# A change to a kernel

A Trainium2 kernel in raw Bass. Each change is traced through the code before it is run; then its result is given, and at the end why.

## The inputs

The reference program's inputs, by name, type and shape:

~~~text
x: float32 [64, 256, 512]
ctx_1024: float32 [64, 256, 512]
g_xattn: float32 [1]
g_ffn: float32 [1]
L0_xattn_Wq: float32 [512, 512]
L0_xattn_bq: float32 [512]
L0_xattn_Wk: float32 [512, 512]
L0_xattn_bk: float32 [512]
L0_xattn_Wv: float32 [512, 512]
L0_xattn_bv: float32 [512]
L0_xattn_Wo: float32 [512, 512]
L0_xattn_bo: float32 [512]
L0_ffn_W_r: float32 [512, 512]
L0_ffn_W_k: float32 [512, 512]
L0_ffn_W_v: float32 [512, 512]
L0_ffn_mu_r: float32 [512]
L0_ffn_mu_k: float32 [512]
~~~

## The kernel

This version passes the check below. Parts that the changes do not touch are left out, as marked.

~~~python
import math
from contextlib import ExitStack
import concourse.bass as bass
from concourse import mybir
P = 128
BANK = 512
EPS = 1e-5
DMA_INC = 16
ALU = mybir.AluOpType
ACT = mybir.ActivationFunctionType
AX = mybir.AxisListType
F32 = mybir.dt.float32
# ... lines 13 to 15 left out
def attention_pass(nc, psum, w_hi, w_lo, eye_sb, minus_half, mix_weights, x, ctx_t, g, wq_t, bq, wk_t, bk, wv_t, bv,
                   wo_t, bo, eye, parts_dram, x1):
    B, S, D = x.shape
    C = D // P
    HD = 32
    H = D // HD
# ... lines 22 to 26 left out
    KROWS = 3 * HD
    MROW = KROWS
    SROWS = KROWS + 2
    SHIFT = 12 * math.log(2.0) / SCALE
    PAIRS = C // 2
    HP = H // PAIRS
    STACK = DMA_INC * 3
    HG = 2
    G = H // HG
    assert S == 2 * P and T == 2 and D == BANK and C == 4
    with ExitStack() as scope:
        def sb(name, shape, dt):
            return scope.enter_context(nc.sbuf_tensor(name, shape, dt))
        def sem(name):
            return scope.enter_context(nc.semaphore(name))
# ... lines 42 to 45 left out
        k_stack_odd = sb("k_stack1", [P, H, S], F32R)
        q_stack_odd = sb("q_stack1", [P, H, S], F32R)
        mix_raw = over(("mix_k", "mix_r", "mix_v"))
# ... lines 49 to 53 left out
        q_stack = [sb("q_stack0", [P, H, S], F32R), q_stack_odd]
        k_stack = [sb("k_stack0", [P, H, S], F32R), k_stack_odd]
# ... lines 56 to 58 left out
        gate = sb("gate_a", [P, 1], F32)
        out_bias = sb("out_bias", [P, D], F32)
        x_sb = [sb(f"x_sb{j}", [P, D], F32) for j in range(T)]
        stats = sb("stats_a", [P, T, 6], F32)
        mean_var = sb("mean_var_a", [P, T, 2], F32)
        var_eps = sb("var_eps_a", [P, T], F32)
        rstd = sb("rstd_a", [P, T], F32)
        ctx_raw = sb("ctx_raw", [P, C, S], F32)
        v_sb = [sb(f"v_sb{i}", [P, T, H, VW], BF16) for i in range(2)]
        row_max = sb("row_max", [P, H, T], F32)
        max_row = sb("max_row", [H * T, 2, P], F32R)
        probs = sb("probs", [P, T, S], F32)
        probs_hi = [sb(f"probs_hi{i}", [P, T, S], F16) for i in range(2)]
        probs_lo = [sb(f"probs_lo{i}", [P, T, S], F16) for i in range(2)]
        inv_sum = sb("inv_sum", [P, HG, T], F32)
        o_sum = sb("o_sum", [P, HG, T, HD], F32)
        o_first = [sb(f"o_first{i}", [P, T, HC, HD], F32) for i in range(2)]
        o_rest = [sb(f"o_rest{c}", [P, T, HC, HD], F32) for c in range(1, C)]
        o_hi = [sb(f"o_hi{j}", [P, C, P], F32R) for j in range(T)]
        o_lo = [sb(f"o_lo{j}", [P, C, P], F32R) for j in range(T)]
        res = [sb(f"res{j}", [P, D], F32) for j in range(T)]
        ones_row = o_rest[0][0:1, 0, :, :].rearrange("p h d -> p (h d)")
        acc = psum[0:2]
        s_bank = psum[2:4]
# ... lines 83 to 88 stand in the diff
        w_hi_ready = {n: sem(f"w{n}_hi_ready") for n in "qkvo"}
        w_lo_ready = {n: sem(f"w{n}_lo_ready") for n in "qkvo"}
        gate_ready = sem("gate_ready_a")
        gated = sem("gated_a")
        bias_psum = sem("bias_psum")
        bias_ready = sem("bias_ready")
        mix_in = {n: sem(f"f{n}_in") for n in "rkv"}
        mix_small_in = sem("mix_small_in")
        mix_hi_ready = {n: sem(f"f{n}_hi_ready") for n in "rkv"}
        mix_ready = sem("mix_ready")
        mix_gate_ready = sem("mix_gate_ready")
        mix_gated = sem("mix_gated")
        x_in = [sem(f"x_in{j}") for j in range(T)]
        ln_step = sem("ln_step")
        rstd_ready = sem("rstd_ready")
        xn_ready = sem("xn_ready")
        xt_psum = sem("xt_psum")
        xt_hi = sem("xt_hi")
        xt_lo = sem("xt_lo")
        ctx_in = sem("ctx_in")
        ctx_hi_ready = sem("ctx_hi_ready")
        ctx_lo_ready = sem("ctx_lo_ready")
        k_psum = sem("k_psum")
        k_hi_ready = sem("k_hi_ready")
# ... lines 113 to 118 left out
        k_stacked = [sem(f"k_stacked{i}") for i in range(PAIRS)]
        q_stacked = [sem(f"q_stacked{i}") for i in range(PAIRS)]
        v_psum = sem("v_psum")
        v1_ready = sem("v1_ready")
        v_rest = sem("v_rest")
        v2_ready = sem("v2_ready")
        v_ready = sem("v_ready")
        s_psum = sem("s_psum")
        max_ready = sem("max_ready")
        max_psum = sem("max_psum")
        max_copied = sem("max_copied")
        max_stacked = sem("max_stacked")
        st_psum = sem("st_psum")
        probs_ready = sem("probs_ready")
        probs_lo_ready = sem("probs_lo_ready")
        pv_psum = sem("pv_psum")
        pv_read = sem("pv_read")
        o_ready = sem("o_ready")
        ot_psum = sem("ot_psum")
        ot_hi = sem("ot_hi")
        ot_lo = sem("ot_lo")
        o_psum = sem("o_psum")
        res_in = [sem(f"res_in{j}") for j in range(T)]
        res_biased = sem("res_biased")
# ... lines 143 to 149 stand in the diff
        def run(eng, step):
            for s in range(-1, FIRST_STEADY):
                step(s, s)
            with eng.Fori(0, (LAST_STEADY - FIRST_STEADY) // 2) as i:
                for j in range(2):
                    step(2 * i + (FIRST_STEADY + j), FIRST_STEADY + j)
            for s in range(LAST_STEADY, B + 4):
                step(s, s)
        def has(n):
            return 0 <= n < B
        def chunks(w):
            return w.rearrange("(c p) n -> p c n", p=P)
        def split_hi(n, raw, done):
            nc.scalar.activation(w_hi[n][:, :, :], raw[:, :, :], ACT.Copy).then_inc(done, 1)
# ... lines 164 to 171 stand in the diff
        @block.sync
        def _(sp):
            def save(b, n, pair, which, ready, saved):
                sp.wait_ge(ready, 2 * b + pair + 1)
                cs = slice(2 * pair, 2 * pair + 2)
                dst = parts_dram[which, n % 2, :, :, :].rearrange("(c p) a t -> p c (a t)", p=P)
                sp.dma_start(dst[:, cs, :], parts[:, cs, :, :].rearrange("p c a t -> p c (a t)").bitcast(F32)).then_inc(saved[pair], DMA_INC)
            def stack(b, n, pair, which, dst, order, saved, stacked):
                if n == 1 and pair == 0:
                    sp.wait_ge(w_lo_ready["qo"[which]], 1)
                sp.wait_ge(saved[pair], DMA_INC * (b + 1))
                hs = slice(HP * pair, HP * pair + HP)
                for i, part in enumerate(order):
                    src = parts_dram[which, n % 2, :, part, :].rearrange("(h p) t -> p h t", p=HD)
                    sp.dma_start(dst[n % 2][HD * i:HD * i + HD, hs, :].bitcast(F32), src[:, hs, :])\
                        .then_inc(stacked[pair], DMA_INC)
            def stack_k(b, n, pair, through):
                if n >= 2 and not through:
                    sp.wait_ge(st_psum, H * (b - 2) + (pair + 1) * HP)
                stack(b, n, pair, 0, k_stack, (0, 1, 0), k_saved, k_stacked)
            def stack_q(b, n, pair):
                stack(b, n, pair, 1, q_stack, (0, 0, 1), q_saved, q_stacked)
            def store(b, j):
                sp.wait_ge(x1_ready, 2 * b + j + 1)
                sp.dma_start(x1[b, j * P:(j + 1) * P, :], res[j][:, :]).then_inc(x1_out[j], DMA_INC)
            def step(s, n):
# ... lines 198 to 230 left out
                if n == B:
# ... lines 232 to 239 left out
            def load_mix_weights():
                for dst, src in mix_weights["small"]:
                    sp.dma_start(dst[:, :], src).then_inc(mix_small_in, DMA_INC)
                sp.wait_ge(q_psum, 2 * B)
                sp.dma_start(mix_raw["mix_k"][:, :, :], chunks(mix_weights["k"])).then_inc(mix_in["k"], DMA_INC)
                for pair in range(PAIRS):
                    sp.wait_ge(q_saved[pair], DMA_INC * B)
                sp.dma_start(mix_raw["mix_r"][:, :, :], chunks(mix_weights["r"])).then_inc(mix_in["r"], DMA_INC)
                sp.wait_ge(v_psum, 2 * B)
                sp.dma_start(mix_raw["mix_v"][:, :, :], chunks(mix_weights["v"])).then_inc(mix_in["v"], DMA_INC)
            run(sp, step)
            for j in range(T):
                sp.wait_ge(x1_out[j], DMA_INC * B)
        @block.gpsimd
        def _(pool):
            def probs_rest(b, n, u):
                pool.wait_ge(probs_ready, H * b + u + 1)
                nc.gpsimd.tensor_tensor(probs_lo[u % 2][:, :, :], probs[:, :, :], probs_hi[u % 2][:, :, :],
                                        ALU.subtract).then_inc(probs_lo_ready, 1)
            def context_lo(b, n, half):
                pool.wait_ge(ctx_hi_ready, 2 * b + half + 1)
                cs = slice(half * C // 2, (half + 1) * C // 2)
                nc.gpsimd.tensor_tensor(ctx_lo[n % 2][:, cs, :], ctx_raw[:, cs, :],
                                        ctx_hi[n % 2][:, cs, :].bitcast(F32), ALU.subtract).then_inc(ctx_lo_ready, 1)
            def bias(b, n, j):
                if n == 0 and j == 0:
                    pool.wait_ge(bias_ready, 2)
# ... lines 267 to 274 stand in the diff
                    if k in (10, 14) and has(n - 3):
                        bias(s - 3, n - 3, (k - 10) // 4)
                    if k == 13 and has(n + 1):
                        if n == -1:
                            pool.wait_ge(consts, 1)
                        pool.wait_ge(ln_step, 5 * (s + 2))
                        nc.gpsimd.tensor_tensor(rstd[:, :], var_eps[:, :], minus_half[:, 0:T], ALU.pow)\
                            .then_inc(rstd_ready, 1)
            run(pool, step)
        @block.scalar
        def _(act):
            def exp_hi(b, n, u):
                act.wait_ge(st_psum, H * b + u + 1)
                if n > 0 or u >= 2:
                    act.wait_ge(pv_psum, H * b + u - 1)
                nc.scalar.activation(probs_hi[u % 2][:, :, :].rearrange("p a t -> p (a t)"), st_bank[u % 2][:, :],
                                     ACT.Exp, scale=SCALE)
            def exp(b, n, u):
                if n > 0 or u > 0:
                    act.wait_ge(probs_lo_ready, H * b + u)
                nc.scalar.activation(probs[:, :, :].rearrange("p a t -> p (a t)"), st_bank[u % 2][:, :],
                                     ACT.Exp, scale=SCALE).then_inc(probs_ready, 1)
            def transposed_hi(b, n, j):
# ... lines 298 to 316 left out
            def values_1(b, n, j):
                act.wait_ge(v_psum, 2 * b + j + 1)
                if n >= 2:
                    act.wait_ge(pv_psum, H * (b - 1))
                nc.scalar.activation(value_part(n, j, 0), acc[j][:, :].rearrange("p (h d) -> p h d", h=H),
                                     ACT.Copy).then_inc(v1_ready, 1)
            def values_2(b, n, j):
                act.wait_ge(v_rest, 2 * b + j + 1)
                nc.scalar.activation(value_part(n, j, 1), res[j][:, :].rearrange("p (h d) -> p h d", h=H),
                                     ACT.Copy).then_inc(v2_ready, 1)
            def output_hi(b, n, j):
                act.wait_ge(ot_psum, 2 * b + j + 1)
                if n > 0:
                    act.wait_ge(o_psum, 2 * b + j - 1)
                nc.scalar.activation(o_hi[j][:, :, :], acc[1 - j][:, :].rearrange("p (c t) -> p c t", c=C),
                                     ACT.Copy).then_inc(ot_hi, 1)
            def step(s, n):
                for k in range(H):
                    if k in (2, 4) and has(n):
                        projected_hi(s, n, k // 2 - 1, bk_sb, acc[k // 2 - 1], k_psum, k_hi_ready)
                    if k in (6, 8) and has(n - 1):
                        values_1(s - 1, n - 1, (k - 6) // 2)
                    if k in (10, 12) and has(n):
                        i = (k - 10) // 2
                        projected_hi(s, n, i, bq_sb, acc[i], q_psum, q_hi_ready)
                    if has(n - 2):
                        exp_hi(s - 2, n - 2, k)
                    if k in (1, 3) and has(n):
                        transposed_hi(s, n, k // 2)
                    if k in (5, 7) and has(n - 3):
                        output_hi(s - 3, n - 3, (k - 5) // 2)
                    if k in (7, 9) and has(n - 1):
# ... lines 349 to 356 stand in the diff
                        act.wait_ge(output_small_in, 3 * DMA_INC)
                        nc.scalar.activation(gate[:, :], gate[:, :], ACT.Tanh).then_inc(gate_ready, 1)
                    if n == 1 and k == 2:
                        act.wait_ge(gated, 1)
                        split_hi("o", raw["o"], w_hi_ready["o"])
                    if n == B and k == 15:
                        act.wait_ge(mix_small_in, 3 * DMA_INC)
                        mix_gate = mix_weights["gate"]
                        nc.scalar.activation(mix_gate[:, :], mix_gate[:, :], ACT.Tanh).then_inc(mix_gate_ready, 1)
                    if n == B + 2 and k in (8, 9):
                        w, at = (("k", "k"), ("r", "q"))[k - 8]
                        act.wait_ge(mix_in[w], DMA_INC)
                        split_hi(at, mix_raw["mix_" + w], mix_hi_ready[w])
                    if n == B + 2 and k == 10:
                        act.wait_ge(mix_gated, 1)
                        split_hi("v", mix_raw["mix_v"], mix_hi_ready["v"])
                    if k in (8, 11) and has(n + 1):
                        cs = slice(0, C // 2) if k == 8 else slice(C // 2, C)
                        act.wait_ge(ctx_in, DMA_INC * (s + 2))
                        if n >= 1 and k == 8:
                            act.wait_ge(v_psum, 2 * s)
                        nc.scalar.activation(ctx_hi[(n + 1) % 2][:, cs, :], ctx_raw[:, cs, :], ACT.Copy)\
                            .then_inc(ctx_hi_ready, 1)
                    if k == 13 and has(n - 1):
                        act.wait_ge(max_copied, 2 * s)
                        for i in range(2):
                            row = q_stack[(n - 1) % 2][MROW + i:MROW + i + 1, :, :]
                            act.dma_start(row.rearrange("o h (j t) -> o (h j) t", j=T).bitcast(F32),
                                          max_row[:, i, :].bitcast(F32)).then_inc(max_stacked, DMA_INC)
            run(act, step)
        @block.vector
# ... lines 388 to 396 stand in the diff
                    dve.wait_ge(w_in["o"], DMA_INC)
                    wo = raw["o"][:, :, :]
                    nc.vector.tensor_scalar(wo, wo, gate[:, 0:1], None, ALU.mult).then_inc(gated, 1)
                if k == 4:
                    dve.wait_ge(bias_psum, 1)
                    nc.vector.scalar_tensor_tensor(out=out_bias[0:1, :], in0=out_bias[0:1, :], scalar=gate[0:1, 0:1],
                                                   in1=pv_bank[0][0:1, :], op0=ALU.mult, op1=ALU.add).then_inc(bias_ready, 1)
                    dve.wait_ge(w_hi_ready["o"], 1)
                    split_lo("o", raw["o"], w_lo_ready["o"])
                if k == 8:
                    dve.wait_ge(bias_psum, 2)
                    nc.vector.tensor_copy(out_bias[:, :], pv_bank[1][:, :]).then_inc(bias_ready, 1)
            def mix_weights_ready(n, k):
                if (n, k) == (B + 1, 0):
                    dve.wait_ge(mix_small_in, 3 * DMA_INC)
                    for mu, one_minus_mu in mix_weights["mu"]:
                        nc.vector.tensor_scalar(one_minus_mu[:, :], mu[:, :], -1.0, 1.0, ALU.mult, ALU.add)\
                            .then_inc(mix_ready, 1)
                if (n, k) == (B + 2, 6):
                    dve.wait_ge(mix_gate_ready, 1)
                    dve.wait_ge(mix_in["v"], DMA_INC)
                    wv = mix_raw["mix_v"][:, :, :]
                    nc.vector.tensor_scalar(wv, wv, mix_weights["gate"][:, 0:1], 0.5, ALU.mult, ALU.mult)\
                        .then_inc(mix_gated, 1)
                if n == B + 2 and k in (8, 9, 15):
# ... lines 422 to 428 left out
            def normalise(b, n, grp):
# ... lines 430 to 432 left out
                dve.wait_ge(pv_psum, H * b + HG * (grp + 1))
# ... lines 434 to 447 left out
            def values_rest(b, n, j):
# ... lines 449 to 454 left out
                nc.vector.tensor_tensor(res[j][:, :].rearrange("p (h d) -> p h d", h=H),
                                        acc[j][:, :].rearrange("p (h d) -> p h d", h=H), part,
                                        ALU.subtract).then_inc(v_rest, 1)
            def values_3(b, n, j):
                dve.wait_ge(v2_ready, 2 * b + j + 1)
                v = v_sb[n % 2][:, j, :, :]
                nc.vector.tensor_tensor(v[:, :, 2 * HD:3 * HD], res[j][:, :].rearrange("p (h d) -> p h d", h=H),
                                        v[:, :, HD:2 * HD], ALU.subtract).then_inc(v_ready, 1)
            def transposed_lo(b, j):
                dve.wait_ge(xt_hi, 2 * b + j + 1)
                at = slice(j * P, (j + 1) * P)
                nc.vector.tensor_tensor(xn_lo[:, :, at], acc[1 - j][:, :].rearrange("p (c t) -> p c t", c=C),
                                        xn_hi[:, :, at].bitcast(F32), ALU.subtract).then_inc(xt_lo, 1)
            def projected_lo(b, pair, bias, bank, hi_ready, lo_ready):
                dve.wait_ge(hi_ready, 2 * b + pair + 1)
                for c in range(2 * pair, 2 * pair + 2):
                    at = (c % 2) * S
                    last = nc.vector.scalar_tensor_tensor(out=parts[:, c, 1, :], in0=bank[:, at:at + S],
                                                          scalar=bias[:, c:c + 1], in1=parts[:, c, 0, :].bitcast(F32),
                                                          op0=ALU.add, op1=ALU.subtract)
                last.then_inc(lo_ready, 1)
            def output_lo(b, j):
                dve.wait_ge(ot_hi, 2 * b + j + 1)
                nc.vector.tensor_tensor(o_lo[j][:, :, :], acc[1 - j][:, :].rearrange("p (c t) -> p c t", c=C),
                                        o_hi[j][:, :, :].bitcast(F32), ALU.subtract).then_inc(ot_lo, 1)
            def maximum(b, n, u):
                dve.wait_ge(s_psum, H * b + u + 1)
                if n > 0 and u == 0:
                    dve.wait_ge(max_psum, b)
                nc.vector.tensor_reduce(row_max[:, u, :], s_bank[u % 2][:, :].rearrange("p (j t) -> p j t", j=T),
                                        AX.X, ALU.max).then_inc(max_ready, 1)
            def statistics(b, n):
                if n > 0:
                    dve.wait_ge(ln_step, 5 * b)
                for j in range(T):
                    dve.wait_ge(x_in[j], DMA_INC * (b + 1))
                    nc.vector.bn_stats(stats[:, j, :], x_sb[j][:, :]).then_inc(ln_step, 1)
            def variance(b):
                for j in range(T):
                    nc.vector.bn_aggr(mean_var[:, j, :], stats[:, j, :]).then_inc(ln_step, 1)
                dve.wait_ge(ln_step, 5 * b + 2 * T)
                nc.vector.tensor_scalar(var_eps[:, :], mean_var[:, :, 1], EPS, None, ALU.add).then_inc(ln_step, 1)
            def layer_norm(b):
                dve.wait_ge(rstd_ready, b + 1)
                for j in range(T):
                    nc.vector.tensor_scalar(x_sb[j][:, :], x_sb[j][:, :], mean_var[:, j, 0:1], rstd[:, j:j + 1],
# ... lines 501 to 506 stand in the diff
                        dve.wait_ge(max_psum, s)
                        if n >= 2:
                            dve.wait_ge(max_stacked, 2 * DMA_INC * (s - 1))
                        nc.vector.tensor_scalar(max_row[:, 0, :], s_bank[0][0:H * T, 0:P], -SHIFT, None,
                                                ALU.add).then_inc(max_copied, 1)
                        dve.wait_ge(max_copied, 2 * s - 1)
                        nc.vector.scalar_tensor_tensor(out=max_row[:, 1, :], in0=s_bank[0][0:H * T, 0:P],
                                                       scalar=-SHIFT, in1=max_row[:, 0, :].bitcast(F32),
                                                       op0=ALU.add, op1=ALU.subtract).then_inc(max_copied, 1)
                    if k in (1, 3) and has(n):
                        transposed_lo(s, k // 2)
                    if k in (2, 4) and has(n):
                        i = k // 2 - 1
                        projected_lo(s, i, bk_sb, acc[i], k_hi_ready, k_lo_ready)
                    if k in (6, 8) and has(n - 1):
                        values_rest(s - 1, n - 1, (k - 6) // 2)
                    if k in (5, 7) and has(n - 3):
                        output_lo(s - 3, (k - 5) // 2)
# ... lines 525 to 531 stand in the diff
                        if n >= 0:
                            dve.wait_ge(xn_ready, 2 * (s + 1))
                    if k in (0, 2) and has(n - 3):
                        normalise(s - 3, n - 3, G - 2 + k // 2)
                    if 4 <= k and k % 2 == 0 and has(n - 2):
                        normalise(s - 2, n - 2, k // 2 - 2)
                    if k in (7, 9) and has(n - 1):
                        values_3(s - 1, n - 1, (k - 7) // 2)
                    if k == 11 and has(n + 1):
# ... lines 541 to 556 stand in the diff
                        mix_weights_ready(n, k)
                    if k == 14 and has(n - 3):
                        residual(s - 3, 0)
            run(dve, step)
            dve.wait_ge(mix_ready, 5)
# ... lines 562 to 569 stand in the diff
                    pe.wait_ge(probs_ready, H * b + u - 1)
                for t in range(T):
                    last = nc.tensor.matmul(st_bank[u % 2][:, t * S:(t + 1) * S],
                                            k_stack[n % 2][0:SROWS, u, t * P:(t + 1) * P],
                                            q_stack[n % 2][0:SROWS, u, :], start=True, stop=True)
                last.then_inc(st_psum, 1)
            def weighted(b, n, u):
                grp = u // HG
                if n == 0 and u == 0:
                    pe.wait_ge(bias_ready, 2)
                if u == 0:
                    pe.wait_ge(v_ready, 2 * b + 2)
                if u % HG == 0 and (n > 0 or grp >= 2):
                    pe.wait_ge(pv_read, 2 * (G * b + grp - 1))
                pe.wait_ge(probs_lo_ready, H * b + u + 1)
                for j in range(T):
                    at = ((u % HG) * T + j) * VW
                    out = pv_bank[grp % 2][:, at:at + VW]
                    cols = slice(j * P, (j + 1) * P)
                    for t in range(T):
                        v = v_sb[n % 2][:, t, u, :]
                        nc.tensor.matmul(out, probs_hi[u % 2][:, t, cols], v, start=(t == 0), stop=False)
                        last = nc.tensor.matmul(out, probs_lo[u % 2][:, t, cols], v, start=False, stop=(t == T - 1))
                last.then_inc(pv_psum, 1)
            def scores(b, n, u):
# ... lines 595 to 599 left out
                elif u == H // 2:
                    pe.wait_ge(k_stacked[1], STACK * (b + 1))
                    pe.wait_ge(q_stacked[1], STACK * (b + 1))
                if n > 0 or u >= 2:
                    pe.wait_ge(max_ready, H * b + u - 1)
                for j in range(T):
                    last = nc.tensor.matmul(s_bank[u % 2][:, j * S:(j + 1) * S],
                                            q_stack[n % 2][0:KROWS, u, j * P:(j + 1) * P],
                                            k_stack[n % 2][0:KROWS, u, :], start=True, stop=True)
                last.then_inc(s_psum, 1)
            def maxima(b, n):
                pe.wait_ge(max_ready, H * (b + 1))
                nc.tensor.transpose(s_bank[0][0:H * T, 0:P], row_max[:, :, :].rearrange("p h j -> p (h j)"),
# ... lines 613 to 626 left out
            def transposed_product(w, act_hi, act_lo, pair, bank, half):
                c = 2 * pair + half
                cols = slice(c * P, (c + 1) * P)
                out = bank[:, half * S:(half + 1) * S]
# ... lines 631 to 635 left out
            def keys(s, n, pair, half):
                if half == 0:
                    if pair == 0:
                        if n == 0:
                            pe.wait_ge(w_lo_ready["k"], 1)
                        pe.wait_ge(ctx_lo_ready, 2 * (s + 1))
                        if has(n - 4):
                            pe.wait_ge(x1_ready, 2 * (s - 4) + 1)
                        elif n >= 1:
                            pe.wait_ge(q_lo_ready, 2 * s - 1)
                    else:
                        pe.wait_ge(xt_lo, 2 * s + 1)
                last = transposed_product("k", ctx_hi[n % 2], ctx_lo[n % 2], pair, acc[pair], half)
                if half == 1:
                    last.then_inc(k_psum, 1)
            def queries(s, n, pair, half):
                if half == 0:
                    if pair == 0:
                        if n == 0:
                            pe.wait_ge(w_lo_ready["q"], 1)
# ... lines 656 to 664 left out
                last = transposed_product("q", xn_hi, xn_lo, pair, acc[pair], half)
                if half == 1:
                    last.then_inc(q_psum, 1)
            def token_product(w, act_hi, act_lo, bank, half, start, stop):
                for i in (2 * half, 2 * half + 1):
# ... lines 670 to 674 left out
            def values(s, n, j, half):
                if n == 1 and j == 0 and half == 0:
                    pe.wait_ge(w_lo_ready["v"], 1)
                if half == 0:
# ... lines 679 to 688 left out
                last = token_product("v", lambda i: ctx_hi[par][:, i, at], lambda i: ctx_lo[par][:, i, at],
                                     acc[j], half, True, True)
                if half == 1:
# ... lines 692 to 696 left out
                    elif has(n - 4):
                        pe.wait_ge(x1_ready, 2 * (s - 4) + 2)
                    pe.wait_ge(o_ready, G * (s - 2))
                elif has(n - 1):
                    pe.wait_ge(v_rest, 2 * s - 1)
                elif has(n - 4):
                    pe.wait_ge(x1_ready, 2 * (s - 4) + 1)
                for c in range(C):
                    last = nc.tensor.transpose(acc[1 - j][:, c * P:(c + 1) * P], o_chunk(n - 3, c)[:, j, :, :].rearrange("p h d -> p (h d)"),
                                               eye_sb[:, :])
                last.then_inc(ot_psum, 1)
            def output(s, n, j, half):
                if n == 3 and j == 0 and half == 0:
                    pe.wait_ge(w_lo_ready["o"], 1)
                if half == 0:
                    pe.wait_ge(ot_lo, 2 * (s - 3) + (2 if j == 0 else 2))
                    if has(n):
                        pe.wait_ge(q_lo_ready, 2 * s + j + 1)
                    elif has(n - 1) and j == 1:
                        pe.wait_ge(v_rest, 2 * s)
                last = token_product("o", lambda i: o_hi[j][:, i, :], lambda i: o_lo[j][:, i, :],
                                     acc[j], half, True, True)
                if half == 1:
# ... lines 720 to 739 stand in the diff
                    if 8 <= k < 12 and has(n):
                        queries(s, n, (k - 8) // 2, k % 2)
                    if k >= 12 and has(n - 3):
                        output(s, n, (k - 12) // 2, k % 2)
                    for u in now[1:]:
                        scores(s - 1, n - 1, u)
                    if k == 12 and has(n - 1):
                        maxima(s - 1, n - 1)
                    if n == 1 and k in (2, 6):
                        output_bias(k)
            def output_bias(k):
                if k == 2:
                    pe.wait_ge(gated, 1)
                    for c in range(C):
                        last = nc.tensor.matmul(pv_bank[0][0:1, :], bv_sb[:, c:c + 1], raw["o"][:, c, :],
                                                start=(c == 0), stop=(c == C - 1))
                    last.then_inc(bias_psum, 1)
                else:
# ... lines 758 to 764 stand in the diff
    B, S, D = x1.shape
    C = D // P
    TP = 2 * S
    T = TP // P
    STEPS = B // 2
    assert TP == BANK and C == 4 and T == 4
    with ExitStack() as scope:
        def sb(name, shape, dt):
            return scope.enter_context(nc.sbuf_tensor(name, shape, dt))
        def sem(name):
            return scope.enter_context(nc.semaphore(name))
        x_sb = [[sb(f"y{i}_sb{j}", [P, D], F32) for j in range(T)] for i in range(2)]
        stats = sb("stats_f", [P, T, 6], F32)
        mean_var = sb("mean_var_f", [P, T, 2], F32)
        var_eps = sb("var_eps_f", [P, T], F32)
        rstd = sb("rstd_f", [P, T], F32)
        xn = sb("xn_f", [P, T, D], F32)
        xt = sb("xt_f", [P, C, 2, S + 1], F32)
        mixed = {n: sb(f"mixed_{n}", [P, C, TP], F32) for n in "rk"}
        m_hi = {n: sb(f"m{n}_hi", [P, C, TP], F32R) for n in "rk"}
        m_lo = {n: sb(f"m{n}_lo", [P, C, TP], F32R) for n in "rk"}
        kact = sb("kact", [P, C, TP], F32)
        kact_hi = sb("kact_hi", [P, C, TP], F32R)
# ... lines 788 to 801 left out
        k_lo = sem("k_lo_f")
        r_mixed = sem("r_mixed")
# ... lines 804 to 818 left out
        assert (LAST_STEADY - FIRST_STEADY) % 2 == 0
# ... lines 820 to 827 left out
        def has(n):
            return 0 <= n < STEPS
# ... lines 830 to 865 left out
        def _(act):
# ... lines 867 to 891 left out
            def mixed_hi(s, n, c):
                act.wait_ge(r_mixed, C * s + c + 1)
# ... lines 894 to 912 left out
        def _(dve):
# ... lines 914 to 918 left out
                for j in range(T):
                    dve.wait_ge(x_in[n % 2][j], DMA_INC // 2 * (s + (2 - n % 2)))
                    nc.vector.bn_stats(stats[:, j, :], x[j][:, :]).then_inc(ln_step, 1)
            def variance(s):
                for j in range(T):
                    nc.vector.bn_aggr(mean_var[:, j, :], stats[:, j, :]).then_inc(ln_step, 1)
                dve.wait_ge(ln_step, 9 * s + 2 * T)
                nc.vector.tensor_scalar(var_eps[:, :], mean_var[:, :, 1], EPS, None, ALU.add).then_inc(ln_step, 1)
            def normalise(s, n):
                dve.wait_ge(rstd_ready, s + 1)
                if n > 0:
                    dve.wait_ge(xt_psum, C * s)
                for j in range(T):
                    nc.vector.tensor_scalar(xn[:, j, :], x_sb[n % 2][j][:, :], mean_var[:, j, 0:1],
                                            rstd[:, j:j + 1], ALU.subtract, ALU.mult).then_inc(xn_ready, 1)
            def square_lo(s, c):
                dve.wait_ge(act_hi, C * s + c + 1)
                nc.vector.tensor_tensor(kact_lo[:, c, :], kact[:, c, :], kact_hi[:, c, :].bitcast(F32),
                                        ALU.subtract).then_inc(act_lo, 1)
            def mix(s, name, c, done):
                m = mixed[name][:, c, :].rearrange("p (b t) -> p b t", b=2)
                nc.vector.scalar_tensor_tensor(out=m, in0=xt[:, c, :, 0:S], scalar=one_minus_mu[name][:, c:c + 1],
                                               in1=m, op0=ALU.mult, op1=ALU.add).then_inc(done, 1)
# ... lines 942 to 948 stand in the diff
                nc.vector.tensor_copy(m_hi["k"][:, c, :], mixed["k"][:, c, :]).then_inc(k_hi, 1)
# ... lines 950 to 955 stand in the diff
                                        ALU.subtract).then_inc(r_lo, 1)
            def product(s, j):
                dve.wait_ge(tanh_ready, T * s + j + 1)
                dve.wait_ge(v_psum, T * s + j + 1)
                nc.vector.scalar_tensor_tensor(out=tanh_r[:, j, :], in0=tanh_r[:, j, :], scalar=1.0,
                                               in1=kv_bank[j][:, :], op0=ALU.add, op1=ALU.mult)\
                    .then_inc(product_ready, 1)
            def step(s, n):
                if has(n + 1):
                    statistics(s + 1, n + 1)
                    dve.wait_ge(ln_step, 9 * (s + 1) + T)
                    if n >= 0:
                        dve.wait_ge(xn_ready, T * (s + 1))
                if has(n):
                    square_lo(s, 0)
                if has(n + 1):
                    variance(s + 1)
                if has(n):
                    square_lo(s, 1)
                if has(n + 1):
                    normalise(s + 1, n + 1)
                if has(n):
                    for c in range(2, C):
                        square_lo(s, c)
# ... lines 980 to 985 stand in the diff
                    if has(n):
                        product(s, c)
            run(dve, step)
# ... lines 989 to 1000 stand in the diff
                                     start=False, stop=False)
                    last = nc.tensor.matmul(kv_bank[c][:, :], w_lo["k"][:, i, cols], m_hi["k"][:, i, :],
                                            start=False, stop=(i == C - 1))
                last.then_inc(k_psum, 1)
            def token_product(w, hi, lo, bank, j):
                at = slice(j * P, (j + 1) * P)
                for i in range(C):
                    nc.tensor.matmul(bank[:, :], hi[:, i, at], w_hi[w][:, i, :], start=(i == 0), stop=False)
                    nc.tensor.matmul(bank[:, :], hi[:, i, at], w_lo[w][:, i, :], start=False, stop=False)
                    last = nc.tensor.matmul(bank[:, :], lo[:, i, at], w_hi[w][:, i, :], start=False,
                                            stop=(i == C - 1))
                return last
            def receptance(s, n, j):
                if j == 0:
                    pe.wait_ge(r_lo, C * (s + 1))
                if n > 0 or j >= 2:
                    pe.wait_ge(tanh_ready, T * s + j - 1)
                token_product("r", m_hi["r"], m_lo["r"], r_bank[j % 2], j).then_inc(r_psum, 1)
            def values(s, n, j):
                if j == 0:
                    pe.wait_ge(act_lo, C * (s + 1))
                pe.wait_ge(relu_ready, C * s + j + 1)
                token_product("v", kact_hi, kact_lo, kv_bank[j], j).then_inc(v_psum, 1)
# ... lines 1024 to 1032 left out
            def step(s, n):
                if has(n):
                    for c in range(C):
                        keys(s, n, c)
# ... lines 1037 to 1045 left out
def build(nc, x, ctx_t, g_a, wq_t, bq, wk_t, bk, wv_t, bv, wo_t, bo, g_f, fr_t, fk_t, fv_t, mu_r, mu_k, eye,
          parts_dram, x1, out):
    D = x.shape[2]
    C = D // P
# ... lines 1050 to 1066 left out
def kernel(**inputs):
# ... lines 1068 to 1072 left out
    B, S, D = a["x"].shape
# ... lines 1074 to 1079 left out
    data = dict(
        x=a["x"], ctx_t=_np.ascontiguousarray(a["ctx_1024"].transpose(0, 2, 1)), g_a=everywhere(a["g_xattn"]),
        wq_t=t(a["L0_xattn_Wq"]), bq=column(a["L0_xattn_bq"]), wk_t=t(a["L0_xattn_Wk"]), bk=column(a["L0_xattn_bk"]),
        wv_t=t(a["L0_xattn_Wv"]), bv=column(a["L0_xattn_bv"]), wo_t=t(a["L0_xattn_Wo"]),
        bo=_np.ascontiguousarray(a["L0_xattn_bo"].reshape(1, D)), g_f=everywhere(a["g_ffn"]),
        fr_t=t(a["L0_ffn_W_r"]), fk_t=t(a["L0_ffn_W_k"]), fv_t=t(a["L0_ffn_W_v"]),
# ... lines 1086 to 1093 left out
    args["x1"] = nc.dram_tensor("x1_dram", (B, S, D), F32, kind="Internal").ap()
    args["parts_dram"] = nc.dram_tensor("parts_dram", (2, 2, D, 2, S), F32, kind="Internal").ap()
    args["out"] = nc.dram_tensor("out_0", (B, S, D), F32, kind="ExternalOutput").ap()
# ... lines 1097 to 1099 left out
~~~

## The check

Each version is built for the chip and then run in the instruction-level simulator with its race detector on. The run must end, and the outputs must be finite and agree with the reference within bounds. A version can fail by a data race, a semaphore race, a deadlock, NaN or inf, wrong values, a read of memory that it has not written, or a refusal by the build. The simulator fills memory that was never written with NaN and refuses most reads of bytes that still belong to an earlier tile.

## Change 1, to the kernel above

~~~diff
--- before.py
+++ after.py
@@ -83,6 +83,7 @@
         st_bank = psum[4:6]
         pv_bank = psum[6:8]
         consts = sem("consts")
+        minus_rows = sem("minus_rows")
         biases_in = sem("biases_in")
         output_small_in = sem("output_small_in")
         w_in = {n: sem(f"w{n}_in") for n in "qkvo"}
@@ -143,7 +144,8 @@
         x1_ready = sem("x1_ready")
         x1_out = [sem(f"x1_out{j}") for j in range(T)]
         SCORE_SLOTS = (1, 1, 1, 2, 1, 2, 1, 2, 1, 2, 1, 1)
-        assert sum(SCORE_SLOTS) == H
+        FIRST_SCORE_SLOTS = (0, 0, 0, 0, 2, 2, 2, 2, 2, 2, 2, 2)
+        assert sum(SCORE_SLOTS) == H and sum(FIRST_SCORE_SLOTS) == H
         FIRST_STEADY = 4
         LAST_STEADY = B - 2
         assert (LAST_STEADY - FIRST_STEADY) % 2 == 0
@@ -164,8 +166,9 @@
         def split_lo(n, raw, done):
             nc.vector.tensor_tensor(w_lo[n][:, :, :], raw[:, :, :], w_hi[n][:, :, :].bitcast(F32),
                                     ALU.subtract).then_inc(done, 1)
-        def scored(k):
-            return range(sum(SCORE_SLOTS[:k]), sum(SCORE_SLOTS[:k + 1])) if k < len(SCORE_SLOTS) else range(0)
+        def scored(n, k):
+            slots = FIRST_SCORE_SLOTS if n == 1 else SCORE_SLOTS
+            return range(sum(slots[:k]), sum(slots[:k + 1])) if has(n - 1) and k < len(slots) else range(0)
         def o_chunk(n, c):
             return o_first[n % 2] if c == 0 else o_rest[c - 1]
         block = scope.enter_context(nc.Block())
@@ -267,8 +270,14 @@
                 pool.wait_ge(res_in[j], DMA_INC * (b + 1))
                 nc.gpsimd.tensor_tensor(res[j][:, :], res[j][:, :], out_bias[:, :], ALU.add).then_inc(res_biased, 1)
             def step(s, n):
+                if n == 0:
+                    pool.wait_ge(w_lo_ready["k"], 1)
+                    pool.wait_ge(w_lo_ready["q"], 1)
+                    for i, stack in enumerate(k_stack):
+                        nc.gpsimd.memset(stack[MROW:SROWS, :, :].bitcast(F32), -1.0).then_inc(minus_rows, 1)
+                        pool.wait_ge(minus_rows, i + 1)
                 for k in range(H):
-                    if has(n - 2):
+                    if has(n - 2) and n <= B:
                         probs_rest(s - 2, n - 2, k)
                     if k in (9, 12) and has(n + 1):
                         context_lo(s + 1, n + 1, (k - 9) // 3)
@@ -349,8 +358,8 @@
                         values_2(s - 1, n - 1, (k - 7) // 2)
                     if has(n - 2):
                         exp(s - 2, n - 2, k)
-                    if (n, k) in ((-1, 15), (0, 5), (0, 15)):
-                        w = "kqv"[((-1, 15), (0, 5), (0, 15)).index((n, k))]
+                    if (n, k) in ((-1, 14), (-1, 15), (0, 5)):
+                        w = "kqv"[((-1, 14), (-1, 15), (0, 5)).index((n, k))]
                         act.wait_ge(w_in[w], DMA_INC)
                         split_hi(w, raw[w], w_hi_ready[w])
                     if n == 1 and k == 0:
@@ -388,9 +397,12 @@
         def _(dve):
             nc.vector.memset(minus_half[:, :], -0.5).then_inc(consts, 1)
             nc.vector.memset(ones_row, 1.0).then_inc(consts, 1)
-            nc.vector.memset(k_stack[0][MROW:SROWS, :, :].bitcast(F32), -1.0).then_inc(consts, 1)
             for i in range(2):
                 nc.vector.memset(v_sb[i][:, :, :, VW - 1:VW], 1.0).then_inc(consts, 1)
+            def probs_rest(b, n, u):
+                dve.wait_ge(probs_ready, H * b + u + 1)
+                nc.vector.tensor_tensor(probs_lo[u % 2][:, :, :], probs[:, :, :], probs_hi[u % 2][:, :, :],
+                                        ALU.subtract).then_inc(probs_lo_ready, 1)
             def output_weights(k):
                 if k == 0:
                     dve.wait_ge(gate_ready, 1)
@@ -501,6 +513,8 @@
                                             ALU.subtract, ALU.mult).then_inc(xn_ready, 1)
             def step(s, n):
                 for k in range(H):
+                    if n == B + 1:
+                        probs_rest(s - 2, n - 2, k)
                     if k == 0 and has(n - 4):
                         residual(s - 4, 1)
                     if k == 13 and has(n - 1):
@@ -525,7 +539,7 @@
                     if k in (10, 12) and has(n):
                         i = (k - 10) // 2
                         projected_lo(s, i, bq_sb, acc[i], q_hi_ready, q_lo_ready)
-                    for u in scored(k) if has(n - 1) else ():
+                    for u in scored(n, k):
                         maximum(s - 1, n - 1, u)
                     if k == 12 and has(n + 1):
                         dve.wait_ge(ln_step, 5 * (s + 1) + T)
@@ -541,16 +555,12 @@
                         statistics(s + 1, n + 1)
                     if k == 12 and has(n + 1):
                         variance(s + 1)
-                    if (n, k) in ((-1, 14), (0, 6), (0, 15)):
-                        w = "kqv"[((-1, 14), (0, 6), (0, 15)).index((n, k))]
+                    if k == 15 and has(n + 1):
+                        layer_norm(s + 1)
+                    if (n, k) in ((-1, 14), (-1, 15), (0, 6)):
+                        w = "kqv"[((-1, 14), (-1, 15), (0, 6)).index((n, k))]
                         dve.wait_ge(w_hi_ready[w], 1)
                         split_lo(w, raw[w], w_lo_ready[w])
-                    if k == 15 and has(n + 1):
-                        layer_norm(s + 1)
-                    if (n, k) == (0, 15):
-                        dve.wait_ge(w_lo_ready["q"], 1)
-                        dve.wait_ge(w_lo_ready["k"], 1)
-                        nc.vector.memset(k_stack[1][MROW:SROWS, :, :].bitcast(F32), -1.0).then_inc(consts, 1)
                     if n == 1:
                         output_weights(k)
                     if n >= B:
@@ -562,8 +572,8 @@
         @block.tensor
         def _(pe):
             def scores_t(b, n, u):
-                if n == 1 and u == 0:
-                    pe.wait_ge(consts, 6)
+                if n <= 1 and u == 0:
+                    pe.wait_ge(minus_rows, 2)
                 if u == 0:
                     pe.wait_ge(max_stacked, 2 * DMA_INC * (b + 1))
                 if n > 0 or u >= 2:
@@ -720,20 +730,23 @@
                     last.then_inc(o_psum, 1)
             def step(s, n):
                 for k in range(H):
+                    if n == 2 and k == 0:
+                        for half in range(2):
+                            keys(s, n, 0, half)
                     if has(n - 2):
                         scores_t(s - 2, n - 2, k)
                     if k < 2 and has(n - 3):
                         weighted(s - 3, n - 3, H - 2 + k)
                     if k >= 2 and has(n - 2):
                         weighted(s - 2, n - 2, k - 2)
-                    now = list(scored(k)) if has(n - 1) else []
+                    now = scored(n, k)
                     if k in (1, 3) and has(n):
                         transpose_x(s, n, k // 2)
                     if k in (5, 7) and has(n - 3):
                         transpose_o(s, n, (k - 5) // 2)
                     for u in now[:1]:
                         scores(s - 1, n - 1, u)
-                    if k < 4 and has(n):
+                    if k < 4 and has(n) and not (n == 2 and k < 2):
                         keys(s, n, k // 2, k % 2)
                     if 4 <= k < 8 and has(n - 1):
                         values(s, n, (k - 4) // 2, k % 2)
@@ -758,7 +771,7 @@
                     pe.wait_ge(bias_ready, 1)
                     nc.tensor.matmul(pv_bank[1][:, :], ones_row, out_bias[0:1, :], start=True, stop=True)\
                         .then_inc(bias_psum, 1)
-            pe.wait_ge(consts, 5)
+            pe.wait_ge(consts, 4)
             pe.wait_ge(biases_in, 3 * DMA_INC)
             run(pe, step)
 def channel_mix_pass(nc, psum, w_hi, w_lo, eye_sb, minus_half, mu, one_minus_mu, x1, out):
@@ -942,7 +955,6 @@
             def mix_k(s, n, c):
                 dve.wait_ge(xt_ready, C * s + c + 1)
                 mix(s, "k", c, k_mixed)
-                mix(s, "r", c, r_mixed)
                 if n > 0 and c == 0:
                     dve.wait_ge(k_psum, C * s)
                 dve.wait_ge(k_mixed, C * s + c + 1)
@@ -950,6 +962,8 @@
                 dve.wait_ge(k_hi, C * s + c + 1)
                 nc.vector.tensor_tensor(m_lo["k"][:, c, :], mixed["k"][:, c, :], m_hi["k"][:, c, :].bitcast(F32),
                                         ALU.subtract).then_inc(k_lo, 1)
+            def mix_r(s, c):
+                mix(s, "r", c, r_mixed)
             def mix_r_lo(s, n, c):
                 dve.wait_ge(r_hi, C * s + c + 1)
                 nc.vector.tensor_tensor(m_lo["r"][:, c, :], mixed["r"][:, c, :], m_hi["r"][:, c, :].bitcast(F32),
@@ -980,6 +994,11 @@
                 if has(n + 1):
                     for c in range(C):
                         mix_k(s + 1, n + 1, c)
+                        if n >= 0:
+                            mix_r(s + 1, c)
+                    if n < 0:
+                        for c in range(C):
+                            mix_r(s + 1, c)
                 for c in range(C):
                     if has(n + 1):
                         mix_r_lo(s + 1, n + 1, c)
@@ -989,12 +1008,12 @@
         @block.tensor
         def _(pe):
             def keys(s, n, c):
-                if c == 0:
-                    pe.wait_ge(k_lo, C * (s + 1))
                 if n > 0:
                     pe.wait_ge(product_ready, T * s - T + c + 1)
                 cols = slice(c * P, (c + 1) * P)
                 for i in range(C):
+                    if c == 0:
+                        pe.wait_ge(k_lo, C * s + i + 1)
                     nc.tensor.matmul(kv_bank[c][:, :], w_hi["k"][:, i, cols], m_hi["k"][:, i, :],
                                      start=(i == 0), stop=False)
                     nc.tensor.matmul(kv_bank[c][:, :], w_hi["k"][:, i, cols], m_lo["k"][:, i, :],
~~~

### Trace

1. Hunks in diff order.
   - New semaphore `minus_rows`.
   - New table `FIRST_SCORE_SLOTS`; `scored(n, k)` selects it for n == 1.
   - Pool: at n == 0, memsets of rows 96:98 of both `k_stack` tensors; `probs_rest` limited to n <= B.
   - ACT: weight splits at (-1,14), (-1,15), (0,5) for k, q, v.
   - DVE: `k_stack` memsets removed from `consts`; own `probs_rest` at n == B + 1; splits at (-1,14), (-1,15), (0,6); `layer_norm` ahead of the split.
   - PE: `scores_t` waits `minus_rows`; for n == 2, `keys` pair 0 moves before `scores_t`; the initial wait becomes `consts` 4.
   - Channel pass: `mix_r` split from `mix_k`; `keys` waits `k_lo` per chunk at c == 0.

2. Count of `consts`. DVE increments now come from `minus_half` (1), `ones_row` (2), and `v_sb` twice (3, 4). PE waits 4, so both the ones row and the V ones columns are covered. Pool waits 1, which is `minus_half`, still first. The only printed wait for 6 is replaced. Left-out lines cannot be checked for another one.

3. Who writes rows 96:98 before the first read? Pool runs `stack[MROW:SROWS, :, :].bitcast(F32)` for i = 0, 1, and `minus_rows` goes 1, then 2. `scores_t(b, n, 0)` is called with batch arguments 0 and 1 at steps 2 and 3, and `n <= 1 and u == 0` makes both wait for 2. The stack DMAs write `HD * i` to `HD * i + HD`, partitions 0 to 95, so the rows stay -1 for later batches. `scores` reads only `0:KROWS`, 96 rows. A Pool memset of SBUF is a legal operation. Its two halves write different tensors and read nothing.

4. Can the Pool memset of `k_stack[1]` hit raw weights? The old memset waited for `w_lo_ready` of q and k, and the new one waits for both. Each follows `w_hi_ready`, which follows `w_in`, so the DMA write, the ACT read and the DVE read are all complete. The old memset also came after the v split in DVE order, so might raw v lie under `k_stack1`? A `[P, H, S]` F32R tensor holds 16*256*4 = 16384 bytes per partition, and the raw weight view is C*D*4 = 8192. Two raws fit, and the explicit waits name k and q. `stack` at n == 1 waits for q on the k side and o on the q side, which matches k,q under one and v,o under the other. The overlay lines are left out, but the printed waits agree.

5. Weight splits. ACT at (-1,14) and (-1,15) does k and q after its `ctx_hi` work at k = 8 and 11. DVE waits at 14 for `w_hi_ready["k"]`, then does `layer_norm(0)`, whose `rstd_ready` comes from Pool at (-1,13), then q. Pool's new wait is at step 0, after that pow, so no cycle exists among these three. PE's `keys` and `queries` keep their n == 0 waits. The v split at (0,5)/(0,6) precedes `values` at n == 1. SP's loads of `w_in` are left out; the printed code shows no dependence that would hold them.

6. First score slots. Sum is 8*2 = 16 = H (512/32). At n == 1, slots 4 to 11 carry pairs (0,1) to (14,15). `scores(u)` waits `max_ready` u-1, which is maximum u-2. At k = 5, scores 2 and 3 need maxima 0 and 1, done in DVE slot 4. Does DVE slot 4 itself block? `maximum(1)` needs `scores(1)`, issued by PE at k = 4 after `values`, whose v weight is ready from (0,6). After it, `output_weights(4)` waits `bias_psum` 1 from PE k = 2 and `w_hi_ready["o"]` from ACT (1,2). PE k = 6 then waits `bias_ready` 1 from that slot. DVE k = 8 waits `bias_psum` 2 from PE k = 6. At DVE k = 10, `projected_lo` needs queries finished by PE k = 9, and PE k = 9 needs maxima of slot 8 only. `maxima` at k = 12 waits 16, reached in slot 11. No cycle. The second-half stack wait falls at u = 8, k = 8, and SP has only more time.

7. Early `keys` at n == 2. `keys(2, 2, 0, 0)` waits `ctx_lo_ready` 6 (Pool step 1, k = 12) and `q_lo_ready` 3 (DVE step 1, k = 10). The latter means `acc[0]`'s query pair has been read by ACT and DVE. Later step 1 PE work is the second query pair in `acc[1]` and `scores` and `maxima` in `s_bank`, not `acc[0]`. Is half 1 now before `transpose_x(j=0)` a problem? The transpose is read from `acc[1 - j]` = `acc[1]`, so the banks differ. `k_psum` still rises once per pair, and `not (n == 2 and k < 2)` prevents a repeat. Neither keys wait depends on `scores_t` of that step.

8. `probs_rest` handover. Pool covers steps 2 to B, giving H*(B-1) increments; DVE covers B+1, giving 16. Could Pool and DVE increments be confused? DVE's first one waits `probs_ready` H*(B-1)+1. ACT makes that after `act.wait_ge(probs_lo_ready, H * b + u)` with b = B-1, u = 0, which is all of Pool's increments. Each later DVE increment follows the previous one through the same ACT wait. The semaphore therefore climbs in one order. Overwriting `probs_lo[u % 2]` is covered because `exp_hi` waits `pv_psum` H*b+u-1, the end of weighted u-2.

9. Does DVE's in-order stream deadlock at B+1? At k = 2, `probs_rest(2)` needs `exp_hi(2)`, needing weighted(0), needing `pv_read` 2*(G*b-1), that is group 6 of the previous batch. DVE normalised that at k = 0. At k = 4, `exp_hi(4)` needs weighted(2), needing group 7, done at DVE k = 2. At a middle k = 8, weighted(6) is group 3 and needs group 1, normalised at k = 6. At k = 14, weighted(12) needs group 4, normalised at k = 12. At k = 5, `exp(5)` follows `output_hi`, which needs the transpose at PE k = 5; that waits `o_ready` G*(s-2), complete at DVE k = 2, and x1 from `residual(s-4, 1)` at k = 0. The k = 14 residual needs PE k = 13, already ahead of `scores_t(14)`. No cycle closes. The `Fori` passes n = 4 and 5 only, so neither new condition misfires for a B that admits that loop.

10. Operands of the DVE subtraction are F32 and F16 SBUF tensors from partition 0, all in the same quadrant, so the Trainium skill's hang for inputs starting in different quadrants does not arise.

11. Channel pass, DVE. `mix_k` still waits `xt_ready`, then `k_mixed` before `m_hi`, then `k_hi`. `mix_r(c)` follows in program order, so the same `xt_ready` covers it. `r_mixed` still counts c in order. Could the move after `k_psum` C*s block? In step s, `square_lo` for all chunks precedes it and needs the activations of those keys. `mix_r_lo` still follows all mixes. For n < 0, ACT would stall only if it interleaved `mixed_hi` with producing `xt`; those lines are left out. A release of `xt` on `k_lo` would likewise be unseen; `mixed_hi` waits `r_mixed`, giving ACT an order over the reads.

12. Channel pass, PE. At c == 0, matmul i waits `k_lo` C*s+i+1. `k_lo` chunk i follows `k_hi` chunk i, so both operands are complete. After i = 3 the value is C*(s+1), the old wait, so c = 1 to 3 are covered. `product_ready` still guards `kv_bank[c]`, and the start flag is on i == 0 only.

13. Weighing. No printed access or count fails. The riskiest new access is the Pool memset of `k_stack[1]` over former raw weights, closed by `pool.wait_ge(w_lo_ready["q"], 1)` with its k companion. What remains is in lines left out: SP load order, other `consts` waits, and ACT order in the channel pass. The forecast is that the version passes.

Verdict before the run: it passes the check (chance of passing: 83 in 100).

### Result

The version passed the check.

## Why change 1 passed

A near version failed with a data race:

~~~text
RaceCondition: Serialization hazard (Pool instruction with Q7 core 0 writing SBUF partitions 96-111 then Pool instruction with Q7 core 6 writing SBUF partitions 96-111): the earlier instruction is Pool instruction #10 and engine Pool is only synchronized with Pool instructions through #8 when the current instruction issues; two Q7 cores both reading, or both writing, the same 16 SBUF partitions at the same time can corrupt data and hang the Pool engine (seen on trn2 hardware). Make the Pool engine wait for the earlier instruction's completion before it issues the current one.
Earlier instruction:
[cut]
~~~

From that version to this one:

~~~diff
--- before.py
+++ after.py
@@ -274,6 +274,7 @@
                     pool.wait_ge(w_lo_ready["k"], 1)
                     pool.wait_ge(w_lo_ready["q"], 1)
-                    for stack in k_stack:
+                    for i, stack in enumerate(k_stack):
                         nc.gpsimd.memset(stack[MROW:SROWS, :, :].bitcast(F32), -1.0).then_inc(minus_rows, 1)
+                        pool.wait_ge(minus_rows, i + 1)
                 for k in range(H):
                     if has(n - 2) and n <= B:
~~~

The riskiest place is Pool at `n == 0`. `memset(stack[MROW:SROWS, :, :]...)` starts at partition 96, so its Q7 core 0 writes rows 96 and 97, which lie in the block of partitions 96-111 that the message names. A Pool instruction starting at partition 0 over all 128 partitions serves those same partitions with core 6. Different tensors do not help: the message's rule concerns two cores both writing, or both reading, the same 16 partitions.

The GPSIMD page says consecutive Pool instructions are no barrier between cores. It documents the stale read; the write-against-write rule comes from the message.

The near version lacks `pool.wait_ge(minus_rows, i + 1)`. The message puts Pool #10 as the earlier writer, with Pool synchronised only through #8. Likely #10 is a memset and the later instruction is `context_lo` at `k = 9`, whose `ctx_hi_ready` wait orders nothing behind the memsets. With the line, i = 1 waits for `minus_rows` 2, so both memsets finish before any later Pool work.

On the other side, `pow` before the first memset is covered. DVE waits `rstd_ready` in `layer_norm`, then splits q, and Pool waits `w_lo_ready["q"]`. Before the change these rows were written by DVE, so no Q7 core was involved.

The simulator pass settles nothing about the chip.

The trace in hindsight. The forecast was right. The decisive risk was missed, however. Step 3 closed the memsets with "Its two halves write different tensors and read nothing", which is true but does not answer the core-overlap rule, and no step quotes `pool.wait_ge(minus_rows, i + 1)`. Step 13 ranked the raw-weight overlay as riskiest instead. Step 5 did note the `rstd_ready` chain that protects the memsets from the earlier `pow`, though only against a cycle. Steps 2, 4, 5 and 11 rested partly on left-out lines: other `consts` waits, the overlay, SP load order and ACT order. The pass settles these for the simulator's run.

To carry over. When work on a partition slice moves to Pool, count its Q7 cores from the slice's start partition and check that Pool waits for completion between it and neighbouring Pool instructions in which another core also reads, or also writes, the same 16 partitions, even on different tensors.
